# A change to a kernel

A Trainium2 kernel in raw Bass. Each change is traced through the code before it is run; then its result is given, and at the end why.

## The inputs

From the reference program:

~~~python
kernel_name = 'mk_flamingo_gated_d1_seqx_r4_825e32'
~~~

The reference program's inputs, by name, type and shape:

~~~text
x: float32 [4, 512, 512]
ctx_1024: float32 [4, 512, 256]
g_xattn: float32 [1]
g_ffn: float32 [1]
L0_xattn_Wq: float32 [128, 256]
L0_xattn_bq: float32 [128]
L0_xattn_Wk: float32 [128, 256]
L0_xattn_bk: float32 [128]
L0_ffn_W_up: float32 [2048, 512]
L0_ffn_W_gate: float32 [2048, 512]
L0_ffn_W_down: float32 [512, 2048]
~~~

## The kernel

This version passes the check below. Parts that the changes do not touch are left out, as marked.

~~~python
from contextlib import ExitStack
import concourse.bass as bass
from concourse import mybir
def gated_block_kernel(nc, x, xT, ctxT, wqkT, bqk, gates, wugT, wdT, x1_dram, out):
    F32, F16, BF16 = mybir.dt.float32, mybir.dt.float16, mybir.dt.bfloat16
    ALU, ACT, AX = mybir.AluOpType, mybir.ActivationFunctionType, mybir.AxisListType
    P = 128
    NB, ROWS, DM = x.shape
    NC = ctxT.shape[2]
    KD = DM // P
    NT = ROWS // P
    NE = wdT.shape[1]
    WCOLS = NE * KD * P
    NABS = 4
    ACOLS = WCOLS // NABS
    NU = NE // 2
    NN = 2 * NU
# ... lines 18 to 24 left out
    assert DM * (4 * XS) ** 2 < 65504.0 ** 2 and DM * DM * HS < 65504.0
    stack = ExitStack()
    with stack:
        def sb(name, shape, dt=F32):
            return stack.enter_context(nc.sbuf_tensor(name, shape, dt))
        def sem(name):
            return stack.enter_context(nc.semaphore(name))
        x_sb = sb("x_sb", [P, NB * NT * DM])
        xt_flat = sb("xt_sb", [P, NT * KD * P])
        sh = sb("sh", [P, 4 * 2048])
        w_sb = sb("w_sb", [P, 2 * WCOLS])
        xf = sb("xf", [P, NB * KD * ROWS])
# ... lines 37 to 42 stand in the diff
        ones = sb("ones", [P, P])
        NG = NB * NT
        small = sb("small", [P, 200])
        used = [0]
        def cut(n):
            used[0] += n
            return small[:, used[0] - n:used[0]]
        bqk_sb, gate_sb, tanh_sb, warm = (cut(2) for _ in range(4))
        mhalf, mone, magic, nmagic = (cut(1) for _ in range(4))
# ... lines 52 to 55 left out
        km1 = cut(NG)
        wabs = cut(3 * NABS)
        wred, scale, inv, thr, nthr = (cut(3) for _ in range(5))
        su, kap0, kap, c0, c1, c_out = (cut(1) for _ in range(6))
        at_sb = [sh[:, j * 2048:(j + 1) * 2048] for j in range(2)]
        ctx_sb, q_sb, k_sb = sh[:, 4096:5120], sh[:, 5120:5632], sh[:, 5632:6144]
        p_sb = [sh[:, 6144 + j * DM:6144 + (j + 1) * DM] for j in range(2)]
        x2n = [sh[:, 7168 + j * DM:7168 + (j + 1) * DM] for j in range(2)]
        h_ring = [sh[:, s * 2048:(s + 1) * 2048].bitcast(F16) for s in range(4)]
        t_d = x_sb[:, 2 * NT * DM:4 * NT * DM].bitcast(BF16)
# ... lines 66 to 72 stand in the diff
        ps_e, ps_x = bank[2:4], bank[4:6]
        ps_pt, ps_x2t = bank[6], bank[7]
        ps_c = (pair[0], pair[3])
        ps_y, ps_z = pair[1], pair[2]
        d_qk, d_bias, d_gate, d_out, d_spill = (sem(n) for n in ("d_qk", "d_bias", "d_gate", "d_out", "d_spill"))
        d_ctx = [sem(f"d_ctx{b}") for b in range(NB)]
        d_x = [sem(f"d_x{b}") for b in range(NB)]
        d_xt = [sem(f"d_xt{i}") for i in range(NT)]
        d_w = [[sem(f"d_w{m}{c}") for c in range(NABS)] for m in range(3)]
        d_dw = sem("d_dw")
        d_half = [sem(f"d_half{b}") for b in range(2)]
        d_re = [sem(f"d_re{b}") for b in range(2)]
        s_id, s_const, s_tanh, s_abs, s_red, s_thr, s_coef, s_tot, s_cf = (
            sem(n) for n in ("s_id", "s_const", "s_tanh", "s_abs", "s_red", "s_thr", "s_coef", "s_tot", "s_cf"))
        s_proj, s_e, s_pt, s_xm, s_x2t = (sem(n) for n in ("s_proj", "s_e", "s_pt", "s_xm", "s_x2t"))
        s_qk, s_exp, s_at, s_xf = (sem(n) for n in ("s_qk", "s_exp", "s_at", "s_xf"))
        s_max, s_rz, s_pn, s_bs, s_ln1, s_x1, s_ln2, s_x2n = (
# ... lines 90 to 96 stand in the diff
        s_cp1, s_cu2, s_cp5 = sem("s_cp1"), sem("s_cu2"), sem("s_cp5")
        s_c = {c: sem(f"s_c{c}") for c in ("11", "12", "22")}
        s_silu = {c: sem(f"s_silu{c}") for c in ("11", "12", "21", "22")}
        s_mul = {c: sem(f"s_mul{c}") for c in ("11", "12", "21", "22")}
        s_hi = {c: sem(f"s_hi{c}") for c in ("11", "12", "21", "22")}
# ... lines 102 to 114 stand in the diff
            return x_tile(b % 2, i)
        def xf_half(b, h):
            return xf[:, b * KD * ROWS + h * 1024:b * KD * ROWS + (h + 1) * 1024]
        def at_batch(b):
            return at_sb[b % 2].rearrange("p (k m) -> p k m", k=KD)
        def pt_bank(b, i):
            return ps_x2t if b == 0 and i % 2 else ps_pt
        def e_bank(b, i):
            return (ps_x if b == 0 and i >= 2 else ps_e)[i % 2]
        def p_rows(b, i):
            if b == 0 and i >= 2:
                return at_sb[1][:, (i % 2) * DM:(i % 2 + 1) * DM]
            return p_sb[i % 2]
        def xt_tile(i):
            return xt_flat[:, i * KD * P:(i + 1) * KD * P].rearrange("p (k t) -> p k t", k=KD)
        def w_unit(m, u):
            return w_sb[:, m * WCOLS + u * UC:m * WCOLS + (u + 1) * UC]
        def a_unit(m, u):
            return wbf[:, m, u * 2 * UC:u * 2 * UC + UC]
        def a_blk(u, a):
            return wbf[:, :, u * 2 * UC + a * 256:u * 2 * UC + (a + 1) * 256]
        def h_part(n, c, lo):
            o = (HSLOT[c] + 4 * lo) * 512
# ... lines 138 to 142 left out
        def hold(eng, s, value):
            eng.wait_ge(s, value)
            eng.nop(nofuse=True)
        block = stack.enter_context(nc.Block())
        @block.sync
        def _(sp):
            def load_ctx(b):
                if b > 0:
                    sp.wait_ge(s_proj, 2 * b)
                sp.dma_start(ctx_sb, ctxT[b].rearrange("p c r -> p (c r)")).then_inc(d_ctx[b], 16)
            def load_x(b):
                sp.dma_start(x_sb[:, b * NT * DM:(b + 1) * NT * DM].rearrange("p (i n) -> p i n", i=NT),
                             x[b].rearrange("(i p) n -> p i n", p=P)).then_inc(d_x[b], 16)
            def load_xt(b, i):
                if b > 0:
                    sp.wait_ge(s_xm, (b - 1) * NT + i + 1)
                sp.dma_start(xt_tile(i), xT[b, i]).then_inc(d_xt[i], 16)
            def load_ug(m, c):
                sp.dma_start(w_sb[:, m * WCOLS + c * ACOLS:m * WCOLS + (c + 1) * ACOLS],
                             wugT[m][:, c * ACOLS:(c + 1) * ACOLS]).then_inc(d_w[m][c], 16)
            def down_cols(c):
                return wdT.rearrange("p e n -> p (e n)")[:, c * ACOLS:(c + 1) * ACOLS]
            def load_down(c):
                if c >= 2:
                    sp.wait_ge(s_abs, 2 * NABS + c)
                sp.dma_start(xf[:, (2 if c == 0 else 3) * ACOLS:(3 if c == 0 else 4) * ACOLS],
                             down_cols(c)).then_inc(d_w[2][c], 16)
            sp.dma_start(wqk[:, :, :, :], wqkT).then_inc(d_qk, 16)
            load_ctx(0)
            sp.dma_start(bqk_sb[:, :], bqk).then_inc(d_bias, 16)
            sp.dma_start(gate_sb[:, :], gates).then_inc(d_gate, 16)
# ... lines 174 to 193 left out
            for i in range(NT):
                load_xt(2, i)
            load_down(2)
            for i in range(NT):
                load_xt(3, i)
                if i == 0:
                    load_down(3)
# ... lines 201 to 213 stand in the diff
            for b in range(2):
                for i in range(NT):
                    store(b, i).then_inc(d_half[b], 16)
                sp.wait_ge(d_half[b], 16 * NT)
                sp.wait_ge(d_spill, 16 * 8)
                sp.dma_start(x_sb[:, b * NT * DM:(b + 1) * NT * DM].rearrange("p (i n) -> p i n", i=NT),
                             x1_dram[b].rearrange("i p n -> p i n")).then_inc(d_re[b], 16)
            for t in range(8):
                b, i = (3, t) if t < 4 else (2, t - 4)
                sp.wait_ge(s_ev, 4 * LAST_D + t + 1)
                sp.dma_start(out[b, i * P:(i + 1) * P, :], y_tile(b, i)).then_inc(d_out, 16)
            sp.wait_ge(d_out, 16 * 8)
        @block.gpsimd
        def _(pool):
# ... lines 228 to 231 left out
            pool.memset(magic, MAGIC).then_inc(s_const, 1)
            pool.memset(nmagic, -MAGIC).then_inc(s_const, 1)
# ... lines 234 to 246 left out
            def rstd1(b, i):
                g = b * NT + i
                hold(pool, s_ln1, g + 1)
                step(pool.tensor_scalar(ve1[:, i:i + 1], mv1[:, i, 1:2], LN_EPS, 1.0, ALU.add, ALU.mult))
                step(pool.tensor_tensor(r1[:, i:i + 1], ve1[:, i:i + 1], mhalf, ALU.pow))
                step(pool.tensor_tensor(tr1[:, i:i + 1], r1[:, i:i + 1], tanh_sb[:, 0:1], ALU.mult))
                pool.tensor_scalar(km1[:, g:g + 1], mv1[:, i, 0:1], tr1[:, i:i + 1], -1.0, ALU.mult, ALU.mult)\
                    .then_inc(s_r1, 1)
            def rstd2(b, i):
                hold(pool, s_ln2, b * NT + i + 1)
# ... lines 257 to 263 stand in the diff
                pool.tensor_tensor(a_blk(u, S2), a_blk(u, S1), a_blk(u, A11), ALU.subtract).then_inc(s_sum, 1)
            def sums_43(u):
                hold(pool, s_sum, 4 * u + 2)
                pool.tensor_tensor(a_blk(u, S4), a_blk(u, A12), a_blk(u, S2), ALU.subtract).then_inc(s_sum, 1)
                pool.tensor_tensor(a_blk(u, S3), a_blk(u, A11), a_blk(u, A21), ALU.subtract).then_inc(s_sum, 1)
            pool.wait_ge(s_tanh, 1)
            pool.wait_ge(s_const, 5)
            rstd1(0, 0)
            rstd1(0, 1)
            for b in range(NB):
                for i in range(NT):
                    rstd2(b, i)
                    if i + 2 < NT:
# ... lines 277 to 316 stand in the diff
                if m == 0:
                    pe.wait_ge(d_ctx[b], 16)
                for c in range(NC):
                    last = pe.matmul((ps_q, ps_k)[m], wqk[:, c, m, :], ctx_sb[:, c * ROWS:(c + 1) * ROWS],
                                     start=(c == 0), stop=(c == NC - 1))
                last.then_inc(s_proj, 1)
            def energy(b, i):
                if i == 0:
                    pe.wait_ge(s_qk, b * 2 + 2)
# ... lines 326 to 328 left out
            def transpose_p(b, i):
# ... lines 330 to 332 left out
                elif i >= 2:
                    pe.wait_ge(s_at, i - 1)
                for k in range(KD):
                    cols = slice(k * P, (k + 1) * P)
                    last = pe.transpose(pt_bank(b, i)[:, cols], p_rows(b, i)[:, cols], ident[:, :])
                last.then_inc(s_pt, 1)
            def mix(b, i):
# ... lines 340 to 348 left out
                last.then_inc(s_xm, 1)
            def transpose_x(g):
                pe.wait_ge(s_x2n, g + 1)
                pe.wait_ge(s_xf, g)
# ... lines 353 to 355 left out
            def total(lo, hi, count, at):
                pe.wait_ge(s_abs, count)
                pe.matmul(at[:, 0:hi - lo], ones[:, :], wabs[:, lo:hi], start=True, stop=True).then_inc(s_tot, 1)
# ... lines 359 to 363 left out
            project(0, 0)
            project(0, 1)
            for i in range(NT):
                energy(0, i)
            project(1, 0)
            for i in range(NT - 1):
# ... lines 370 to 375 stand in the diff
                if not last:
                    project(b + 1, 1)
                if not first:
                    transpose_x(b * NT - 2)
                for i in range(NT):
# ... lines 381 to 388 stand in the diff
                            total(2 * NABS, 3 * NABS, 3 * NABS, ps_pt)
                        if i > 0:
                            transpose_x(b * NT + i - 2)
                    else:
                        if i == 0:
                            energy(b + 1, 0)
                            energy(b + 1, 1)
                        elif i < NT - 1:
# ... lines 397 to 401 left out
            def product(n, j, dst, a, blk, start):
                u = n % NU
                if n % NU == 0:
                    pe.wait_ge(s_tl, t_done(n, blk))
                hi, lo = xb_hi[:, T_BLK[blk] * 1024:(T_BLK[blk] + 1) * 1024], xb_lo[:, T_BLK[blk] * 1024:(T_BLK[blk] + 1) * 1024]
                for m in range(2):
                    for k in range(2):
                        w = a_unit(m, u) if a < 4 else wbf[:, m, u * 2 * UC + UC:(u + 1) * 2 * UC]
                        o = (a % 4) * 256 + k * P
                        pe.matmul(dst[:, m * 512:(m + 1) * 512], w[:, o:o + P], hi[:, k * 512:(k + 1) * 512],
                                  start=start and k == 0, stop=False, skip_group_check=not start)
                        last = pe.matmul(dst[:, m * 512:(m + 1) * 512], w[:, o:o + P], lo[:, k * 512:(k + 1) * 512],
                                         start=False, stop=k == 1, skip_group_check=not start)
# ... lines 415 to 423 stand in the diff
                    pe.wait_ge(s_red, 3)
                else:
                    pe.wait_ge(s_mul["21"], n - 1)
                if n >= 4:
                    pe.wait_ge(s_ev, 4 * min(n - 3, LAST_D))
                product(n, 1, ps_c[n % 2], A11, "B11", True)
            def product2(n):
                if n == 0:
                    pe.wait_ge(s_exp, NG)
                else:
                    pe.wait_ge(s_c["11"], n)
                product(n, 2, ps_y, A12, "B21", True)
            def product5(n):
                if n == 0:
                    pe.wait_ge(s_x1, NG)
                else:
                    pe.wait_ge(s_c["12"], n)
                if n < NU:
                    pe.wait_ge(s_sum, 4 * n + 1)
                product(n, 5, ps_z, S1, "T1", True)
            def product6(n):
                pe.wait_ge(s_cp1, n + 1)
                if n < NU:
                    pe.wait_ge(s_sum, 4 * n + 2)
                product(n, 6, ps_c[n % 2], S2, "T2", False)
            def product3(n):
                pe.wait_ge(s_cp5, n + 1)
                if n < NU:
                    pe.wait_ge(s_sum, 4 * n + 3)
                product(n, 3, ps_z, S4, "B22", False)
            def product7(n):
                pe.wait_ge(s_cu2, n + 1)
                if n < NU:
                    pe.wait_ge(s_sum, 4 * n + 4)
                product(n, 7, ps_c[n % 2], S3, "T3", False)
            def product4(n):
                pe.wait_ge(s_c["22"], n + 1)
                product(n, 4, ps_c[n % 2], A22, "T4", False)
            def expand(dst, units, b, i, first, last):
                for n in units:
                    for r in range(2):
# ... lines 465 to 471 stand in the diff
                                            stop=last and n == units[-1] and r == 1 and lo == 1)
                if last:
                    ins.then_inc(s_dt, 1)
            def down_half(n):
                q, h = (n - 3) // 2, (n - 3) % 2
                for i in range(NT):
                    if i < 2:
                        pe.wait_ge(s_mul["21"], n)
                    else:
                        pe.wait_ge(s_ev, 4 * (n - 3) + i - 1)
# ... lines 482 to 485 left out
            transpose_x(NG - 2)
            for n in range(NN - 1):
                product6(n)
                product3(n)
                if n == 0:
                    transpose_x(NG - 1)
# ... lines 492 to 504 left out
            pe.wait_ge(s_ev, 4 * LAST_D)
# ... lines 506 to 519 left out
        @block.scalar
        def _(act):
            def sum_abs(m, c):
                act.wait_ge(d_w[m][c], 16)
                if m < 2:
                    src = w_sb[:, m * WCOLS + c * ACOLS:m * WCOLS + (c + 1) * ACOLS]
                else:
                    src = xf[:, (2 if c == 0 else 3) * ACOLS:(3 if c == 0 else 4) * ACOLS]
                k = m * NABS + c
                if k >= 2:
                    act.wait_ge(s_abs, k - 1)
                act.activation((xb_hi, xb_lo)[k % 2][:, 5 * 1024:7 * 1024], src, ACT.Abs,
                               accum_out=wabs[:, m * NABS + c:m * NABS + c + 1]).then_inc(s_abs, 1)
            def bias_qk(b, m):
                if m == 0 and b > 0:
                    act.wait_ge(s_e, b * NT)
                act.wait_ge(s_proj, b * 2 + m + 1)
                act.activation((q_sb, k_sb)[m], (ps_q, ps_k)[m], ACT.Identity,
                               bias=bqk_sb[:, m:m + 1]).then_inc(s_qk, 1)
            def exp_row(b, i):
                if b > 0:
                    act.wait_ge(s_pt, b * NT + i - 1)
                act.wait_ge(s_max, b * NT + i + 1)
                act.activation(p_rows(b, i), e_bank(b, i), ACT.Exp, bias=nmax[:, i:i + 1],
                               accum_out=zsum[:, i:i + 1]).then_inc(s_exp, 1)
            def norm_p(b, i):
                act.wait_ge(s_rz, b * NT + i + 1)
                act.activation(p_rows(b, i), p_rows(b, i), ACT.Copy, scale=rz[:, i:i + 1]).then_inc(s_pn, 1)
# ... lines 548 to 551 left out
            def copy_x(g):
                b, i = g // NT, g % NT
                act.wait_ge(s_x2t, g + 1)
                act.activation(xf[:, b * KD * ROWS:(b + 1) * KD * ROWS].rearrange("p (k t) -> p k t", k=KD)
                               [:, :, i * P:(i + 1) * P],
                               ps_x2t.rearrange("p (k t) -> p k t", k=KD), ACT.Copy, scale=XS).then_inc(s_xf, 1)
            def round_unit(u):
                act.wait_ge(s_inv, 1)
                for m in range(2):
# ... lines 561 to 567 stand in the diff
            def high_t(blk, src):
                k = T_BLK[blk]
                act.activation(xb_hi[:, k * 1024:(k + 1) * 1024], src, ACT.Copy).then_inc(s_th, 1)
            act.wait_ge(d_gate, 16)
            act.activation(tanh_sb[:, :], gate_sb[:, :], ACT.Tanh).then_inc(s_tanh, 1)
            act.wait_ge(d_bias, 16)
# ... lines 574 to 579 left out
            for b in range(NB):
# ... lines 581 to 587 left out
                    bias_qk(b + 1, 1)
                if first:
                    sum_abs(0, 0)
                    sum_abs(0, 1)
                elif not last:
                    copy_x(b * NT - 2)
# ... lines 594 to 599 stand in the diff
                        norm_p(b + 1, NT - 1)
                    if last:
                        copy_x(b * NT + i - 2)
                    elif i == 0:
                        exp_row(b + 1, 0)
                        exp_row(b + 1, 1)
# ... lines 606 to 609 left out
                    elif i < NT - 1:
# ... lines 611 to 617 left out
                    if b == 1:
# ... lines 619 to 621 left out
                        if i == 1:
                            act.wait_ge(s_xf, NT)
                            high_t("B11", xf_half(0, 0))
                        if i == 2:
                            high_t("B21", xf_half(0, 1))
                        if i == 3:
                            sum_abs(2, 0)
                            sum_abs(2, 1)
                    if b == 2:
                        if i == 0:
                            act.wait_ge(s_xf, 2 * NT)
                            high_t("B22", xf_half(1, 1))
# ... lines 634 to 660 stand in the diff
                    if n > 0:
                        act.wait_ge(s_lo["21"], n)
                    src = ps_c[n % 2][:, 0:512]
                else:
                    act.wait_ge(s_c[c], n + 1)
                    src = cb(n, c)[:, 0:512]
                if n == 0:
                    act.wait_ge(s_coef, 1)
                act.activation(cb(n, c)[:, 0:512], src, ACT.Silu, scale=su[:, :]).then_inc(s_silu[c], 1)
# ... lines 670 to 674 left out
            def copy_1(n):
                act.wait_ge(s_p[1], n + 1)
                if n == 0:
                    act.wait_ge(s_tl, 7)
# ... lines 679 to 683 left out
                if n > 0:
                    act.wait_ge(s_lo["12"], n)
                act.activation(cb(n, "12"), ps_c[n % 2][:, :], ACT.Copy).then_inc(s_cu2, 1)
            def copy_5(n):
                act.wait_ge(s_p[5], n + 1)
                if n > 1:
                    act.wait_ge(s_lo["22"], n - 1)
                act.activation(cb(n, "22"), ps_z[:, :], ACT.Copy).then_inc(s_cp5, 1)
            def shift(b, i):
# ... lines 693 to 704 stand in the diff
                high_h(n, "11")
                if n > 0:
                    silu(n - 1, "21")
                copy_u2(n)
                if n > 0:
                    high_h(n - 1, "21")
# ... lines 711 to 734 stand in the diff
                silu(n, "22")
                if n + 1 < NN:
                    copy_1(n + 1)
                high_h(n, "22")
                if n + 1 < NN:
                    silu(n + 1, "11")
                    copy_5(n + 1)
                if n == 6:
                    act.wait_ge(s_xf, NG)
                    high_b(n, "B11", xf_half(2, 0))
                    high_b(n, "B21", xf_half(2, 1))
# ... lines 746 to 748 left out
        def _(dve):
# ... lines 750 to 752 left out
            def row_rsum(b, i):
                hold(dve, s_exp, b * NT + i + 1)
                dve.reciprocal(rz[:, i:i + 1], zsum[:, i:i + 1]).then_inc(s_rz, 1)
# ... lines 756 to 765 left out
            def make_x1(b, i):
                hold(dve, s_r1, b * NT + i + 1)
                dve.wait_ge(s_xm, b * NT + i + 1)
                dve.scalar_tensor_tensor(x_tile(b, i), ps_x[i % 2], tr1[:, i:i + 1], x_tile(b, i),
                                         ALU.mult, ALU.add).then_inc(s_x1, 1)
# ... lines 771 to 778 left out
            def norm_x1(b, i):
# ... lines 780 to 783 left out
                dve.tensor_scalar(x2n[g % 2], x_tile(b, i), mv2[:, i, 0:1], r2[:, i:i + 1],
                                  ALU.subtract, ALU.mult).then_inc(s_x2n, 1)
            def weight_scale(lo, hi, at, before):
                dve.wait_ge(s_tot, 1 if lo == 0 else 2)
                dve.tensor_reduce(wred[:, lo:hi], at[:, 0:(hi - lo) * NABS].rearrange("p (m c) -> p m c", m=hi - lo),
                                  AX.X, ALU.add).then_inc(s_red, 1)
                hold(dve, s_red, before + 1)
# ... lines 791 to 801 stand in the diff
                hold(dve, s_th, t_done(n, blk))
                dve.tensor_tensor(xb_lo[:, cols], src, xb_hi[:, cols], ALU.subtract).then_inc(s_tl, 1)
            row_max(0, 0)
            for i in range(NT):
                if i + 1 < NT:
                    row_max(0, i + 1)
                row_rsum(0, i)
                hold(dve, s_rz, i + 1)
                dve.tensor_scalar(p_rows(0, i), p_rows(0, i), rz[:, i:i + 1], None, ALU.mult).then_inc(s_pn, 1)
# ... lines 811 to 813 left out
            for b in range(NB):
                last = b == NB - 1
                for i in range(NT):
# ... lines 817 to 829 left out
                    if not last and i == 0:
                        row_rsum(b + 1, 0)
                    if not last and i < NT - 1:
                        row_rsum(b + 1, i + 1)
                    if b == 1:
                        if i == 2:
# ... lines 836 to 861 stand in the diff
            norm_x1(NB - 1, NT - 1)
            def add_11(n):
                dve.wait_ge(s_p[2], n + 1)
                hold(dve, s_cp1, n + 1)
                dve.tensor_tensor(cb(n, "11"), ps_y[:, :], cb(n, "11"), ALU.add).then_inc(s_c["11"], 1)
            def add_12(n):
                dve.wait_ge(s_p[3], n + 1)
                hold(dve, s_cu2, n + 1)
                dve.tensor_tensor(cb(n, "12"), ps_z[:, :], cb(n, "12"), ALU.add).then_inc(s_c["12"], 1)
            def add_22(n):
                dve.wait_ge(s_p[7], n + 1)
                hold(dve, s_cp5, n + 1)
                dve.tensor_tensor(cb(n, "22"), ps_c[n % 2][:, :], cb(n, "22"), ALU.add).then_inc(s_c["22"], 1)
            def make_h(n, c):
                hold(dve, s_silu[c], n + 1)
                gate = ps_c[n % 2][:, 512:1024] if c == "21" else cb(n, c)[:, 512:1024]
                dve.scalar_tensor_tensor(cb(n, c)[:, 0:512], cb(n, c)[:, 0:512], kap[:, :], gate,
                                         ALU.mult, ALU.mult).then_inc(s_mul[c], 1)
            def low_h(n, c):
# ... lines 881 to 901 stand in the diff
                    hold(dve, s_coef, 2)
                if 32 <= k < 40 and i == 0:
                    hold(dve, d_re[b % 2], 16)
                if 8 <= k < 16:
                    hold(dve, s_shift, k - 8 + 1)
                if 40 <= k < 48:
                    hold(dve, s_shift, k - 40 + 9)
                dve.scalar_tensor_tensor(y_tile(b, i), at, c_out[:, :], y_tile(b, i), ALU.mult, ALU.add)\
                    .then_inc(s_ev, 1)
            def evict_half(n, i):
                q, h = (n - 3) // 2, (n - 3) % 2
                evict(4 * (n - 3) + i, ps_c[(n - 1) % 2][:, (i % 2) * 512:(i % 2 + 1) * 512], h if q < 4 else 2 + h, i)
            add_11(0)
            make_h(0, "11")
            for n in range(NN):
                down = 3 <= n < NN - 1
                low_h(n, "11")
                if n > 0:
                    make_h(n - 1, "21")
                    low_h(n - 1, "21")
# ... lines 922 to 944 stand in the diff
                make_h(n, "22")
# ... lines 946 to 951 stand in the diff
                    low_t(NU, "B11", xf_half(2, 0))
                    low_t(NU, "B21", xf_half(2, 1))
            make_h(NN - 1, "21")
            low_h(NN - 1, "21")
            for t in range(8):
                b, i = (3, t) if t < 4 else (2, t - 4)
                evict(4 * LAST_D + t, (bank[2:6] + [bank[0], bank[1], bank[6], bank[7]])[t], b, i)
def kernel(x, ctx_1024, g_xattn, g_ffn, L0_xattn_Wq, L0_xattn_bq, L0_xattn_Wk, L0_xattn_bk,
# ... lines 960 to 963 left out
    P = 128
    f = np.ascontiguousarray
    x, ctx = np.asarray(x), np.asarray(ctx_1024)
    NB, T, D = x.shape
# ... lines 968 to 990 left out
~~~

## The check

Each version is built for the chip and then run in the instruction-level simulator with its race detector on. The run must end, and the outputs must be finite and agree with the reference within bounds. A version can fail by a data race, a semaphore race, a deadlock, NaN or inf, wrong values, a read of memory that it has not written, or a refusal by the build. The simulator fills memory that was never written with NaN and refuses most reads of bytes that still belong to an earlier tile.

## Change 1, to the kernel above

~~~diff
--- before.py
+++ after.py
@@ -37,6 +37,7 @@
         xb_hi = sb("xb_hi", [P, 7 * 1024], F16)
         xb_lo = sb("xb_lo", [P, 7 * 1024], F16)
         t_tmp = sb("t_tmp", [P, UC], BF16)[:, :]
+        t3_sb = sb("t3_sb", [P, 1024])[:, :]
         c21 = sb("c21", [P, ROWS])
         wqk = sb("wqk", [P, NC, 2, P])
         ident = sb("ident", [P, P])
@@ -66,7 +67,6 @@
         wbf = w_sb[:, :].bitcast(BF16).rearrange("p (m c) -> p m c", m=2)
         cbuf = {"11": [xf[:, 0:1024]], "12": [xf[:, 1024:2048]],
                 "22": [xf[:, 2048:3072], xf[:, 3072:4096]], "21": [c21[:, :]]}
-        tmp = [xt_flat[:, j * 1024:(j + 1) * 1024] for j in range(2)]
         pair = [stack.enter_context(nc.psum_tensor(f"pair{j}", [P, 1024], F32)) for j in range(4)]
         bank = [pair[j // 2][:, (j % 2) * 512:(j % 2 + 1) * 512] for j in range(8)]
         ps_q, ps_k = bank[0], bank[1]
@@ -90,7 +90,8 @@
             sem(n) for n in ("s_max", "s_rz", "s_pn", "s_bs", "s_ln1", "s_x1", "s_ln2", "s_x2n"))
         s_pool, s_r1, s_r2 = sem("s_pool"), sem("s_r1"), sem("s_r2")
         s_inv, s_round, s_tern, s_sum = (sem(n) for n in ("s_inv", "s_round", "s_tern", "s_sum"))
-        s_beld, s_td = sem("s_beld"), sem("s_td")
+        s_bel, s_tern1 = sem("s_bel"), sem("s_tern1")
+        s_beld, s_td, s_dround, s_tda = (sem(n) for n in ("s_beld", "s_td", "s_dround", "s_tda"))
         s_th, s_tl = sem("s_th"), sem("s_tl")
         s_t1, s_t2, s_t3, s_t4 = (sem(n) for n in ("s_t1", "s_t2", "s_t3", "s_t4"))
         s_p = {j: sem(f"s_p{j}") for j in range(1, 8)}
@@ -102,13 +103,18 @@
         s_lo = {c: sem(f"s_lo{c}") for c in ("11", "12", "21", "22")}
         s_dt, s_ev, s_shift = sem("s_dt"), sem("s_ev"), sem("s_shift")
         A11, A12, A21, A22, S1, S2, S4, S3 = range(8)
-        T_ORDER = ("B11", "B21", "B22", "T1", "T3", "T2", "T4")
+        T_ORDER = ("B11", "B21", "B22", "T3", "T1", "T2", "T4")
         T_ORDER_B = ("B11", "B21", "T1", "T2", "B22", "T3", "T4")
         T_BLK = {"B11": 0, "B21": 1, "B22": 2, "T1": 3, "T2": 4, "T3": 5, "T4": 6}
         HSLOT = {"11": 0, "12": 1, "21": 2, "22": 3}
         LAST_D = NN - 4
         def t_done(n, blk):
             return T_ORDER.index(blk) + 1 if n < NU else 7 + T_ORDER_B.index(blk) + 1
+        def wait_ternary(eng, u):
+            if u == 1:
+                eng.wait_ge(s_tern1, 2)
+            else:
+                eng.wait_ge(s_tern, max(u, 1))
         def x_tile(b, i):
             return x_sb[:, (b * NT + i) * DM:(b * NT + i + 1) * DM]
         def y_tile(b, i):
@@ -201,13 +207,21 @@
             def spill(g):
                 sp.wait_ge(s_x1, g + 1)
                 sp.dma_start(x1_dram[g // NT - 2, g % NT], x_tile(g // NT, g % NT)).then_inc(d_spill, 16)
-            for g in range(8, NG):
+            def stage_down(c):
+                if c == 0:
+                    sp.wait_ge(s_xm, NG)
+                elif c == 1:
+                    sp.wait_ge(s_td, 4)
+                else:
+                    sp.wait_ge(s_tda, c - 1)
+                sp.dma_start(xt_flat[:, :], down_cols(c)).then_inc(d_dw, 16)
+            for g in range(8, NG - 2):
                 spill(g)
-            for c in range(4):
-                sp.wait_ge(s_xm, NG)
-                if c > 0:
-                    sp.wait_ge(s_td, 2 * c)
-                sp.dma_start(xt_flat[:, :], down_cols(c)).then_inc(d_dw, 16)
+            stage_down(0)
+            spill(NG - 2)
+            spill(NG - 1)
+            for c in range(1, 4):
+                stage_down(c)
             def store(b, i):
                 sp.wait_ge(s_ev, 24 + b * NT + i + 1)
                 return sp.dma_start(out[b, i * P:(i + 1) * P, :], y_tile(b, i))
@@ -257,7 +271,8 @@
                 step(pool.tensor_scalar(ve2[:, i:i + 1], mv2[:, i, 1:2], LN_EPS, 1.0, ALU.add, ALU.mult))
                 pool.tensor_tensor(r2[:, i:i + 1], ve2[:, i:i + 1], mhalf, ALU.pow).then_inc(s_r2, 1)
             def sum_1(u):
-                hold(pool, s_tern, u + 1)
+                wait_ternary(pool, u)
+                pool.nop(nofuse=True)
                 pool.tensor_tensor(a_blk(u, S1), a_blk(u, A21), a_blk(u, A22), ALU.add).then_inc(s_sum, 1)
             def sum_2(u):
                 hold(pool, s_sum, 4 * u + 1)
@@ -277,40 +292,52 @@
                         rstd1(b, i + 2)
                     elif b + 1 < NB:
                         rstd1(b + 1, i + 2 - NT)
-                    if b == 2 and i == 1:
+                    if b == 2 and i == 0:
                         pool.wait_ge(s_red, 2)
                         coef(pool.tensor_scalar(kap0[:, :], scale[:, 0:1], XS / HS, 0.0, ALU.mult, ALU.add))
                         coef(pool.tensor_tensor(kap[:, :], kap0[:, :], mone[:, :], ALU.pow))
                         pool.tensor_scalar(su[:, :], scale[:, 0:1], 1.0 / XS, 0.0, ALU.mult, ALU.add).then_inc(s_coef, 1)
-                    if b == 3 and i == 0:
+                    if b == 2 and i == 1:
+                        sum_1(0)
+                        sum_2(0)
+                    if b == 2 and i == 2:
+                        hold(pool, s_t3, 1)
                         hold(pool, s_t1, 1)
                         hold(pool, s_tl, t_done(0, "B11"))
-                        pool.tensor_tensor(xf_half(0, 0), xf_half(1, 1), xf_half(0, 0), ALU.add).then_inc(s_t2, 1)
-                    if b == 3 and i == 1:
-                        sum_1(0)
-                        sum_2(0)
-                    if b == 3 and i == 2:
+                        pool.tensor_tensor(xf_half(0, 0), t3_sb, xf_half(0, 0), ALU.add).then_inc(s_t2, 1)
+                    if b == 2 and i == 3:
+                        sums_43(0)
+                    if b == 3 and i == 0:
                         hold(pool, s_t2, 1)
                         hold(pool, s_tl, t_done(0, "B21"))
                         pool.tensor_tensor(xf_half(0, 1), xf_half(0, 1), xf_half(0, 0), ALU.subtract).then_inc(s_t4, 1)
-            sums_43(0)
-            pool.wait_ge(s_thr, 1)
+                    if b == 3 and i == 1:
+                        sum_1(1)
+                    if b == 3 and i == 2:
+                        sum_2(1)
+            sums_43(1)
+            sum_1(2)
+            sum_2(2)
+            sums_43(2)
+            pool.wait_ge(s_thr, 2)
             coef(pool.tensor_tensor(c0[:, :], scale[:, 0:1], scale[:, 1:2], ALU.mult))
             coef(pool.tensor_scalar(c1[:, :], scale[:, 2:3], c0[:, :], 1.0 / HS, ALU.mult, ALU.mult))
             pool.tensor_tensor(c_out[:, :], c1[:, :], tanh_sb[:, 1:2], ALU.mult).then_inc(s_coef, 1)
-            for u in range(1, NU):
+            for u in range(3, NU):
                 sum_1(u)
                 sum_2(u)
                 sums_43(u)
             hold(pool, s_xf, NG)
-            hold(pool, s_td, 8)
-            pool.tensor_tensor(tmp[0], xf_half(3, 1), xf_half(3, 0), ALU.subtract).then_inc(s_t3, 1)
+            hold(pool, s_tl, t_done(0, "T4"))
+            pool.tensor_tensor(t3_sb, xf_half(3, 1), xf_half(3, 0), ALU.subtract).then_inc(s_t3, 1)
             hold(pool, s_t3, 2)
             pool.tensor_tensor(xf_half(3, 0), xf_half(3, 0), xf_half(2, 0), ALU.subtract).then_inc(s_t1, 1)
-            pool.tensor_tensor(tmp[1], tmp[0], xf_half(2, 0), ALU.add).then_inc(s_t2, 1)
+            hold(pool, s_t1, 2)
+            hold(pool, s_tl, t_done(NU, "B11"))
+            pool.tensor_tensor(xf_half(2, 0), t3_sb, xf_half(2, 0), ALU.add).then_inc(s_t2, 1)
             hold(pool, s_t2, 2)
             hold(pool, s_tl, t_done(NU, "B21"))
-            pool.tensor_tensor(xf_half(2, 1), xf_half(2, 1), tmp[1], ALU.subtract).then_inc(s_t4, 1)
+            pool.tensor_tensor(xf_half(2, 1), xf_half(2, 1), xf_half(2, 0), ALU.subtract).then_inc(s_t4, 1)
         @block.tensor
         def _(pe):
             def project(b, m):
@@ -370,6 +397,8 @@
                 transpose_p(0, i)
             for b in range(NB):
                 first, last = b == 0, b == NB - 1
+                if b == 2:
+                    pe.wait_ge(s_red, 1)
                 if not (first or last):
                     project(b + 1, 0)
                 transpose_p(b, NT - 1)
@@ -381,8 +410,8 @@
                     if not last and i == NT - 1:
                         transpose_p(b + 1, NT - 2)
                     mix(b, i)
-                    if b == 2 and i == 0:
-                        pe.wait_ge(s_qk, 7)
+                    if b == 1 and i == 2:
+                        pe.wait_ge(s_qk, 5)
                         total(0, 2 * NABS, 2 * NABS, ps_q)
                     if last:
                         if i == 1:
@@ -415,9 +444,9 @@
                 last.then_inc(s_p[j], 1)
             def product1(n):
                 if n < NU:
-                    pe.wait_ge(s_tern, n + 1)
+                    wait_ternary(pe, n)
                 if n == 0:
-                    pe.wait_ge(s_red, 1)
+                    pe.wait_ge(s_qk, 8)
                 elif n == 1:
                     pe.wait_ge(s_at, NG)
                     pe.wait_ge(s_xf, NG)
@@ -465,7 +494,10 @@
                         c = ("11", "21")[r] if b % 2 == 0 else ("12", "22")[r]
                         pe.wait_ge(s_lo[c], n + 1)
                         e = 2 * (n % NU) + r
-                        pe.wait_ge(s_td, e // 2 + 1)
+                        if e < 4:
+                            pe.wait_ge(s_td, e + 1)
+                        else:
+                            pe.wait_ge(s_tda, e // 4)
                         for lo in range(2):
                             ins = pe.matmul(dst, h_part(n, c, lo)[:, i * P:(i + 1) * P], t_d[:, e * DM:(e + 1) * DM],
                                             start=first and n == units[0] and r == 0 and lo == 0,
@@ -561,7 +593,7 @@
                     act.activation(w_unit(m, u), w_unit(m, u), ACT.Identity, bias=magic,
                                    scale=inv[:, m:m + 1]).then_inc(s_round, 1)
             def sign_unit(u):
-                act.wait_ge(s_round, 2 * u + 2)
+                act.wait_ge(s_round, 2 * max(u, 1))
                 act.activation(wbf[:, :, u * 2 * UC:u * 2 * UC + UC],
                                w_sb[:, :].rearrange("p (m c) -> p m c", m=2)[:, :, u * UC:(u + 1) * UC],
                                ACT.Sign, bias=nmagic).then_inc(s_tern, 1)
@@ -594,6 +626,9 @@
                     if b == 1:
                         sum_abs(1, 0)
                         sum_abs(1, 1)
+                    if b == 2:
+                        round_unit(0)
+                        sign_unit(0)
                 for i in range(NT):
                     if not last and i == NT - 1:
                         copy_at(b + 1, NT - 2)
@@ -634,27 +669,26 @@
                         if i == 1:
                             sum_abs(2, 2)
                         if i == 2:
-                            round_unit(0)
+                            act.wait_ge(s_abs, 2 * NABS + 3)
+                            act.wait_ge(s_t3, 1)
+                            high_t("T3", t3_sb)
                         if i == 3:
                             act.wait_ge(s_t1, 1)
                             high_t("T1", xf_half(1, 0))
-                            sign_unit(0)
                     if last:
                         if i == 0:
                             sum_abs(2, 3)
-                            act.wait_ge(s_abs, 3 * NABS)
-                            act.wait_ge(s_t3, 1)
-                            high_t("T3", xf_half(1, 1))
-                        if i == 1:
-                            round_unit(1)
-                        if i == 2:
                             act.wait_ge(s_t2, 1)
                             high_t("T2", xf_half(0, 0))
-                            sign_unit(1)
+                        if i == 1:
+                            round_unit(2)
+                        if i == 2:
+                            sign_unit(2)
+                            act.wait_ge(s_t4, 1)
+                            act.wait_ge(s_abs, 3 * NABS)
+                            high_t("T4", xf_half(0, 1))
                         if i == 3:
-                            round_unit(2)
-            act.wait_ge(s_t4, 1)
-            high_t("T4", xf_half(0, 1))
+                            round_unit(3)
             def silu(n, c):
                 if c == "21":
                     act.wait_ge(s_p[4], n + 1)
@@ -693,12 +727,19 @@
                 act.wait_ge(s_ev, 4 * (b if b < 2 else b + 6) + i + 1)
                 act.activation(y_tile(b, i), y_tile(b, i), ACT.Identity, bias=km1[:, b * NT + i:b * NT + i + 1])\
                     .then_inc(s_shift, 1)
+            def ternary_down(c):
+                act.wait_ge(d_dw, 16 * (c + 1))
+                act.wait_ge(d_spill, 16 * 8)
+                act.wait_ge(s_thr, 2)
+                act.activation(xt_flat[:, :], xt_flat[:, :], ACT.Identity, bias=magic, scale=inv[:, 2:3])\
+                    .then_inc(s_dround, 1)
+                act.wait_ge(s_dround, c)
+                act.activation(t_d[:, c * ACOLS:(c + 1) * ACOLS], xt_flat[:, :], ACT.Sign, bias=nmagic).then_inc(s_tda, 1)
             def high_b(n, blk, src):
                 act.wait_ge(s_p[{"B11": 1, "B21": 2, "T1": 5, "T2": 6, "B22": 3, "T3": 7, "T4": 4}[blk]], NU)
                 high_t(blk, src)
             copy_1(0)
             copy_5(0)
-            sign_unit(2)
             silu(0, "11")
             copy_x(NG - 2)
             for n in range(NN):
@@ -711,24 +752,35 @@
                 if n == 0:
                     copy_x(NG - 1)
                 silu(n, "12")
-                if n in (0, 2, 3, 4, 5):
-                    round_unit({0: 3, 2: 4, 3: 5, 4: 6, 5: 7}[n])
-                if n in (1, 3):
-                    sign_unit({1: 3, 3: 4}[n])
-                if n in (3, 4, 5):
-                    sign_unit(n + 2)
-                if n == 4 or n == 5 or n == 12 or n == 13:
+                if n == 0:
+                    sign_unit(3)
+                if n == 2:
+                    round_unit(4)
+                if n == 3:
+                    sign_unit(4)
+                    round_unit(5)
+                    sign_unit(5)
+                if n == 4:
+                    ternary_down(1)
+                    round_unit(6)
+                if n == 5:
+                    sign_unit(6)
+                    round_unit(7)
+                    sign_unit(7)
+                if n in (6, 8):
+                    ternary_down(n // 2 - 1)
+                if n in (7, 9, 12, 13):
                     for i in range(NT):
-                        shift({4: 0, 5: 1, 12: 2, 13: 3}[n], i)
+                        shift({7: 0, 9: 1, 12: 2, 13: 3}[n], i)
                 if n == 7:
                     act.wait_ge(s_t1, 2)
                     high_b(n, "T1", xf_half(3, 0))
                     act.wait_ge(s_t2, 2)
-                    high_b(n, "T2", tmp[1])
+                    high_b(n, "T2", xf_half(2, 0))
                     high_b(n, "B22", xf_half(3, 1))
                 if n == 8:
                     act.wait_ge(s_t3, 2)
-                    high_b(n, "T3", tmp[0])
+                    high_b(n, "T3", t3_sb)
                     act.wait_ge(s_t4, 2)
                     high_b(n, "T4", xf_half(2, 1))
                 high_h(n, "12")
@@ -791,11 +843,18 @@
                 dve.tensor_scalar(scale[:, lo:hi], wred[:, lo:hi], 1.0 / (P * WCOLS), Q_EPS, ALU.mult, ALU.add)\
                     .then_inc(s_red, 1)
                 hold(dve, s_red, before + 2)
-                if lo == 0:
-                    dve.reciprocal(inv[:, lo:hi], scale[:, lo:hi]).then_inc(s_inv, 1)
-                else:
-                    dve.tensor_scalar(thr[:, lo:hi], scale[:, lo:hi], 0.5, None, ALU.mult).then_inc(s_red, 1)
-                    dve.tensor_scalar(nthr[:, lo:hi], scale[:, lo:hi], -0.5, None, ALU.mult).then_inc(s_thr, 1)
+                dve.reciprocal(inv[:, lo:hi], scale[:, lo:hi]).then_inc(s_inv, 1)
+                dve.tensor_scalar(thr[:, lo:hi], scale[:, lo:hi], 0.5, None, ALU.mult).then_inc(s_red, 1)
+                dve.tensor_scalar(nthr[:, lo:hi], scale[:, lo:hi], -0.5, None, ALU.mult).then_inc(s_thr, 1)
+            def unit_ternary(m, u):
+                hold(dve, s_thr, 1)
+                hold(dve, s_red, 3)
+                if m > 0:
+                    hold(dve, s_tern1, m)
+                dve.tensor_scalar(t_tmp, w_unit(m, u), nthr[:, m:m + 1], None, ALU.is_lt).then_inc(s_bel, 1)
+                hold(dve, s_bel, m + 1)
+                dve.scalar_tensor_tensor(a_unit(m, u), w_unit(m, u), thr[:, m:m + 1], t_tmp,
+                                         ALU.is_gt, ALU.subtract).then_inc(s_tern1, 1)
             def low_t(n, blk, src):
                 k = T_BLK[blk]
                 cols = slice(k * 1024, (k + 1) * 1024)
@@ -836,26 +895,29 @@
                             low_t(0, "B11", xf_half(0, 0))
                         if i == 3:
                             low_t(0, "B21", xf_half(0, 1))
+                    if b == 1 and i == 3:
+                        weight_scale(0, 2, ps_q, 0)
                     if b == 2:
                         if i == 0:
-                            weight_scale(0, 2, ps_q, 0)
+                            unit_ternary(0, 1)
+                            hold(dve, s_xf, 2 * NT)
+                            dve.tensor_tensor(t3_sb, xf_half(1, 1), xf_half(1, 0), ALU.subtract).then_inc(s_t3, 1)
                         if i == 1:
-                            low_t(0, "B22", xf_half(1, 1))
-                            hold(dve, s_tl, t_done(0, "B22"))
-                            dve.tensor_tensor(xf_half(1, 1), xf_half(1, 1), xf_half(1, 0), ALU.subtract)\
-                                .then_inc(s_t3, 1)
-                        if i == 2:
                             hold(dve, s_t3, 1)
                             dve.tensor_tensor(xf_half(1, 0), xf_half(1, 0), xf_half(0, 0), ALU.subtract)\
                                 .then_inc(s_t1, 1)
+                            low_t(0, "B22", xf_half(1, 1))
+                        if i == 2:
+                            unit_ternary(1, 1)
+                        if i == 3:
+                            low_t(0, "T3", t3_sb)
                     if last:
                         if i == 0:
                             low_t(0, "T1", xf_half(1, 0))
                         if i == 1:
-                            low_t(0, "T3", xf_half(1, 1))
+                            low_t(0, "T2", xf_half(0, 0))
                         if i == 2:
-                            weight_scale(2, 3, ps_pt, 2)
-                            low_t(0, "T2", xf_half(0, 0))
+                            weight_scale(2, 3, ps_pt, 3)
                     if not (last and i == NT - 1):
                         norm_x1(b, i)
             low_t(0, "T4", xf_half(0, 1))
@@ -881,21 +943,19 @@
                 hold(dve, s_hi[c], n + 1)
                 dve.tensor_tensor(h_part(n, c, 1), cb(n, c)[:, 0:512], h_part(n, c, 0), ALU.subtract)\
                     .then_inc(s_lo[c], 1)
-            def ternary_down(c):
-                cols = slice(c * ACOLS, (c + 1) * ACOLS)
-                if c == 0:
+            def ternary_down(e):
+                if e == 0:
                     hold(dve, d_spill, 16 * 8)
-                    hold(dve, s_thr, 1)
-                    hold(dve, s_red, 5)
-                hold(dve, d_dw, 16 * (c + 1))
-                for j in range(2):
-                    part = xt_flat[:, j * 1024:(j + 1) * 1024]
-                    if 2 * c + j > 0:
-                        hold(dve, s_td, 2 * c + j)
-                    dve.tensor_scalar(t_tmp, part, nthr[:, 2:3], None, ALU.is_lt).then_inc(s_beld, 1)
-                    hold(dve, s_beld, 2 * c + j + 1)
-                    dve.scalar_tensor_tensor(t_d[:, c * ACOLS + j * 1024:c * ACOLS + (j + 1) * 1024], part,
-                                             thr[:, 2:3], t_tmp, ALU.is_gt, ALU.subtract).then_inc(s_td, 1)
+                    hold(dve, s_thr, 2)
+                    hold(dve, s_red, 6)
+                    hold(dve, d_dw, 16)
+                else:
+                    hold(dve, s_td, e)
+                part, tmp = xt_flat[:, e * DM:(e + 1) * DM], t_tmp[:, 0:DM]
+                dve.tensor_scalar(tmp, part, nthr[:, 2:3], None, ALU.is_lt).then_inc(s_beld, 1)
+                hold(dve, s_beld, e + 1)
+                dve.scalar_tensor_tensor(t_d[:, e * DM:(e + 1) * DM], part, thr[:, 2:3], tmp,
+                                         ALU.is_gt, ALU.subtract).then_inc(s_td, 1)
             def evict(k, at, b, i):
                 dve.wait_ge(s_dt, k + 1)
                 if k == 0:
@@ -922,23 +982,21 @@
                 add_12(n)
                 if down:
                     evict_half(n, 0)
+                if n in (1, 2):
+                    ternary_down(2 * n - 2)
                 make_h(n, "12")
-                if n == 1:
-                    ternary_down(0)
                 if down:
                     evict_half(n, 1)
                     if n == 7:
                         low_t(NU, "T1", xf_half(3, 0))
-                        low_t(NU, "T2", tmp[1])
+                        low_t(NU, "T2", xf_half(2, 0))
                     if n == 8:
-                        low_t(NU, "T3", tmp[0])
+                        low_t(NU, "T3", t3_sb)
                     evict_half(n, 2)
                     if n == 7:
                         low_t(NU, "B22", xf_half(3, 1))
                     if n == 8:
                         low_t(NU, "T4", xf_half(2, 1))
-                    if n in (3, 4, 5):
-                        ternary_down(n - 2)
                     evict_half(n, 3)
                 low_h(n, "12")
                 add_22(n)
@@ -946,6 +1004,8 @@
                 if n + 1 < NN:
                     add_11(n + 1)
                 low_h(n, "22")
+                if n in (1, 2):
+                    ternary_down(2 * n - 1)
                 if n + 1 < NN:
                     make_h(n + 1, "11")
                 if n == 6:
~~~

### Trace

1. Hunks in order.
 - New SBUF tensor `t3_sb` (1024 fp32); `tmp` over `xt_flat` removed.
 - New semaphores `s_bel`, `s_tern1`, `s_dround`, `s_tda`.
 - `T_ORDER` puts T3 fourth and T1 fifth; `wait_ternary` is added.
 - SP: `stage_down(0)` goes before the last two spills; later chunks wait on `s_td`/`s_tda`.
 - Pool: coefficients, sums, T2 and T4 move earlier; the second-half T3/T2 use `t3_sb` and `xf_half(2, 0)`.
 - PE: `total(0, ...)` moves to b=1, i=2; a wait on `s_red` 1 at b=2; `product1` and `expand` waits change.
 - ACT: unit 0 moves to before the b=2 row loop, unit 1 is dropped; T3, T2, T4 high parts are moved; new `ternary_down(c)`.
 - DVE: `weight_scale(0, 2, ps_q, 0)` moves to b=1, i=3, and `weight_scale` now makes `inv`/`thr`/`nthr` for the range of each call; `unit_ternary`; T3/T1/T2 moved; `ternary_down(e)` by 512 columns.

2. Space. `at_sb` of 2048 columns viewed as KD × ROWS, with 1024-column halves, goes with ROWS=512, KD=4, DM=512, NT=4, NB=4, NE=16, WCOLS=8192, UC=1024, NC=2. Bytes per partition: `x_sb`, `sh`, `xf` 3 × 32768 = 98304; `w_sb` 65536; `xt_sb` 8192; `xb_hi` and `xb_lo` 28672; `t_tmp` 2048; `t3_sb` 4096; `c21` 2048; `wqk` 2048; `ident` and `ones` 1024; `small` 800. The total is 212768. The Trainium skill gives about 208 KiB usable, so the total just fits.

3. `s_red` now counts reduce 1, scale 2, thr 3 for the first call, and 4, 5, 6 for the second. The call `weight_scale(2, 3, ps_pt, 3)` holds 4 and 5; `ternary_down` holds 6; `unit_ternary` holds 3. One unchanged line is stale: `product1(1)` still has `pe.wait_ge(s_red, 3)`, which formerly meant that the second reduce had read `ps_pt`, half of `ps_c[1]`. Can `product1(1)` overwrite `ps_pt` too early? It also has `pe.wait_ge(s_xf, NG)`. That needs `copy_x(15)`, hence `transpose_x(15)`, hence `s_x2n` 16 from DVE's final `norm_x1`. DVE reached that only past `hold(dve, s_red, before + 1)`, value 4, which is the completion of the reduce. The order holds through that chain.

4. Does the early `total` on `ps_q` collide with projections? At b=1, i=2 `bias_qk(2, 0)` has read `ps_q` (`pe.wait_ge(s_qk, 5)`). The next write of `ps_q`, `project(3, 0)`, follows `if b == 2: pe.wait_ge(s_red, 1)`. `product1(0)` then takes `pe.wait_ge(s_qk, 8)`, so the last bias reads of both halves of pair 0 are complete. These are ordered. Where ACT issues some of the first eight `sum_abs` calls is left out.

5. Ternary counters. `s_round` receives two per unit for 0, 2, 3, ...: `sign_unit(0)` waits 2, `sign_unit(2)` waits 4, `sign_unit(3)` waits 6. `s_tern` becomes 1, 2, 3 for units 0, 2, 3, matching `max(u, 1)`. Unit 1 raises `s_tern1` to 2 through m=0 and m=1; m=1 holds 1 before reusing `t_tmp`. The consumers wait for 2. The numbers agree.

6. T blocks, first half. ACT's high order is B11, B21, B22 (b=2, i=0), T3 (b=2, i=2), T1 (b=2, i=3), T2, T4. DVE's low order is B11, B21, B22 (b=2, i=1), T3 (b=2, i=3), T1, T2, T4. Both match `T_ORDER`. The T3 value is in `t3_sb`; T1 overwrites `xf_half(1, 0)` after `hold(dve, s_t3, 1)`; T2 on Pool holds `s_t3`, `s_t1` and the B11 low part. The sources are ordered.

7. Where do T3's parts land? `T_BLK["T3"]` is 5, so both parts occupy columns 5120:6144. That range is also scratch for `sum_abs`: `(xb_hi, xb_lo)[k % 2][:, 5 * 1024:7 * 1024]`. For the high part, ACT waits `act.wait_ge(s_abs, 2 * NABS + 3)`, value 11, so k=0..10 are complete, and k=10 was the last user of `xb_hi`. The high part is protected.

8. The low part is in `xb_lo`, whose last scratch user is k=11: `sum_abs(2, 3)`, with 2·4+3=11 and 11 % 2 = 1. It is issued in `if last: if i == 0:`, later on ACT than T3's high part. DVE now runs `low_t(0, "T3", t3_sb)` at b=2, i=3. Its only wait is `hold(dve, s_th, t_done(n, blk))`, value 4, met by the b=2, i=2 activation. Nothing there concerns `s_abs` 12. The removed lines were `act.wait_ge(s_abs, 3 * NABS)` before `high_t("T3", ...)`, which formerly kept the low part behind k=11.

9. Could ACT be ordered behind DVE's T3 write before k=11 instead? In b=3, i=0, ACT first does `copy_x(10)`, which depends on `s_x2n` 11 from `norm_x1(2, 2)`. That precedes `low_t(0, "T3", ...)` on DVE; `norm_x1(2, 3)` follows it but feeds `copy_x(11)`, at i=1. `norm_p(3, 3)` needs `s_rz` 16, produced by `row_rsum(3, 3)` at b=2, i=2, also before. `sum_abs(2, 3)` itself waits `d_w[2][3]` and `s_abs` 10; the load waits `s_abs` 11 and, through `load_xt(3, 0)`, `s_xm` 9. None follows the T3 write. Thus the two writes of `xb_lo[:, 5120:6144]` are unordered. The engines are independent processors ordered only by semaphores, as the Trainium skill's architecture page states. If k=11 lands second, T3's low part holds fp16 absolute weights, and `product7` for units below NU would read them.

10. Remaining places. T4 keeps `act.wait_ge(s_abs, 3 * NABS)`, so its column range is safe. T1 and T2 occupy blocks 3 and 4, outside the scratch. For the down weights, `expand` waits `s_td` e+1 for e<4 and `s_tda` e//4 for e=4..15, matching four DVE pieces and three ACT chunks. `stage_down(1)` waits `s_td` 4 before overwriting `xt_flat`, and DVE and ACT wait `d_spill` before writing `t_d`. In the second half, T2 overwrites `xf_half(2, 0)` after T1 (`s_t1` 2) and after B11's low part.

11. Weighing. Build space fits, and the counters traced give no stuck wait on the printed lines. The fault is the moved T3 low part against the scratch output of `sum_abs(2, 3)`: a DVE write and an ACT write on the same `xb_lo` bytes with no ordering edge. The race detector should meet it before an output comparison could show wrong values; without a detector the T3 product could be corrupted. The forecast is a data race.

Verdict before the run: it fails with a data race (chance of passing: 5 in 100).

### Result

The version failed with a data race.

~~~text
RaceCondition: Single-core race (core 0)
WRITE(xb_lo) without proper synchronization with prior op WRITE(xb_lo) which is Activation instruction #85, but this WRITE is only synchronized with Activation instructions through #78.
Prior Instruction I-3296 : ACT Activation wait:S[s_abs]>=10 out=[dt.float16@xb_lo_set+5120:[[7168, 128], [1, 2048]], dt.float32@small_set+135:[[200, 128], [1, 1]]] in=[dt.float32@xf_set+6144:[[8192, 128], [1, 2048]], 0, 1, 0] func=ActivationFunctionType.Abs  update:S[s_abs]++1
Current Instruction I-4240 : DVE TensorTensor out=[dt.float16@xb_lo_set+5120:[[7168, 128], [1, 1024]]] in=[dt.float32@t3_sb_set:[[1024, 128], [1, 1024]], dt.float16@xb_hi_set+5120:[[7168, 128], [1, 1024]]] op=AluOpType.subtract  update:S[s_tl]++1
~~~

## Trying a fix

Steps 7 to 9 found this fault: I-3296 is `sum_abs(2, 3)` writing `xb_lo` columns 5120:7168; I-4240 is T3's low part at 5120:6144, behind only ACT #78, while the scratch writer is #85. A second printed fault remains: `evict(8, ...)` at n=5 holds `s_shift` 1, which ACT now produces at n=7, after results that DVE can no longer supply.

~~~diff
--- before.py
+++ after.py
@@ -725,5 +725,5 @@
                 act.activation(cb(n, "22"), ps_z[:, :], ACT.Copy).then_inc(s_cp5, 1)
             def shift(b, i):
-                act.wait_ge(s_ev, 4 * (b if b < 2 else b + 6) + i + 1)
+                act.wait_ge(s_ev, 4 * (2, 5, 8, 9)[b] + i + 1)
                 act.activation(y_tile(b, i), y_tile(b, i), ACT.Identity, bias=km1[:, b * NT + i:b * NT + i + 1])\
                     .then_inc(s_shift, 1)
@@ -910,8 +910,8 @@
                         if i == 2:
                             unit_ternary(1, 1)
-                        if i == 3:
-                            low_t(0, "T3", t3_sb)
                     if last:
                         if i == 0:
+                            hold(dve, s_abs, 3 * NABS)
+                            low_t(0, "T3", t3_sb)
                             low_t(0, "T1", xf_half(1, 0))
                         if i == 1:
@@ -963,6 +963,8 @@
                 if 32 <= k < 40 and i == 0:
                     hold(dve, d_re[b % 2], 16)
-                if 8 <= k < 16:
-                    hold(dve, s_shift, k - 8 + 1)
+                if 16 <= k < 20:
+                    hold(dve, s_shift, k - 16 + 1)
+                if 28 <= k < 32:
+                    hold(dve, s_shift, k - 28 + 5)
                 if 40 <= k < 48:
                     hold(dve, s_shift, k - 40 + 9)
~~~

The wait for `s_abs` 12 covers every scratch write, and T3 still precedes T1 in the low order. ACT reaches `sum_abs(2, 3)` from `norm_x1(2, 2)`, so no cycle appears. Shifts of batch 0 now fall between evictions 8..11 and 16..19, those of batch 1 between 20..23 and 28..31, matching n=7 and n=9. No space is added. Left-out waits and other moved work remain a risk, but a pass is likelier than not. Chance of passing: 77 in 100.

The patched version passed the check.

With both faults patched, the check finds no further fault; the patched version was not run on a chip. The patch cures both: T3's low part follows `s_abs` 12, and each shift has its own pair of evictions. It gives up T3's early slot at b=2, i=3. No run showed the deadlock or tested the shift hunks alone. The forecast's "no cycle appears" rested partly on left-out lines.

## Why change 1 failed

Two writes of the same bytes from different engines need a semaphore path from the last earlier write. The Trainium skill states that engines order only by semaphores and that unsynced access is a real hazard. Before the change, `act.wait_ge(s_abs, 3 * NABS)` stood ahead of T3's high part, and `low_t` inherited it through `s_th`. The change left T3 only a wait for `2 * NABS + 3`, enough for the high buffer but not for the low one. A chip could keep fp16 scratch as T3's low part and compute wrong products (not run).

The second fault follows another rule: an engine must not hold for a count whose producer waits, in program order, for something the held engine issues later. Before the change the `shift(0, i)` calls at n=4 met the hold of `evict` at n=5. At n=7 they come after `silu(5, "22")`, which needs `add_22(5)`, and DVE issues that after the held evict.

The trace in hindsight. The forecast of a data race was right. Step 8 decided it, by following `xb_lo` to k=11 and finding that the wait for 4 on `s_th` says nothing about `s_abs` 12; step 9 then looked for an indirect order. Part of step 9 rested on left-out ACT, PE and DVE lines; the message's #78 against #85 settles that no order reaches DVE. Step 10 is false in "T4 keeps `act.wait_ge(s_abs, 3 * NABS)`": that wait stood before T3, T4 had just `act.wait_ge(s_t4, 1)`, and the change moved it. Its conclusion for T4 still holds. The other counts checked agree, 212768 bytes and T3's 4 among them. Step 11's "no stuck wait on the printed lines" misses the deadlock behind the race: the trace never set the new iterations of `shift` against the unchanged hold in `evict`. The race stopped the run before it could show. The patched version moves the holds to `16 <= k < 20` and `28 <= k < 32` and keeps the shifts at n=7 and n=9, with waits from `s_ev` 9 and 21 up.

To carry over. When a block is computed earlier, list every instruction that reads or writes its destination columns, scratch uses included, for each destination buffer separately, and check that the waits left behind order the block against all of them. When a producer is moved later, find each unchanged wait on its count and check that the waiting engine can still reach what the producer needs.
